# A change to a kernel

A Trainium2 kernel in raw Bass. Each change is traced through the code before it is run; then its result is given, and at the end why.

## The inputs

The reference program's inputs, by name, type and shape:

~~~text
L0_attn_x: float32 [4, 1024, 128]
L0_attn_Wq: float32 [128, 1024]
L0_attn_bq: float32 [1024]
L0_attn_Wk: float32 [128, 1024]
L0_attn_bk: float32 [1024]
L0_attn_Wv: float32 [128, 1024]
L0_attn_bv: float32 [1024]
L0_attn_Wo: float32 [1024, 128]
L0_attn_bo: float32 [128]
L0_ffn_gate_w: float32 [8, 128]
L0_ffn_expert_bias: float32 [8]
L0_ffn_w_up: float32 [8, 512, 128]
L0_ffn_w_down: float32 [8, 128, 512]
~~~

## The kernel

This version passes the check below. Parts that the changes do not touch are left out, as marked.

~~~python
from contextlib import ExitStack
import numpy as np
import concourse.bass as bass
# ... lines 4 to 17 stand in the diff
H, DH = 16, 64
HD = H * DH
NHP = HD // P
VZ = DH + 1
# ... lines 22 to 24 left out
F32, F16, BF16 = mybir.dt.float32, mybir.dt.float16, mybir.dt.bfloat16
I32, U32 = mybir.dt.int32, mybir.dt.uint32
ALU = mybir.AluOpType
ACT = mybir.ActivationFunctionType
AX_X = mybir.AxisListType.X
# ... lines 30 to 33 left out
FEATURE = 2.0 ** -14
BIAS_ONE = 2.0 ** 11
XSCALE = 4096.0
W_UP, W_DOWN, W_QKV, W_OUT = range(4)
def constants():
# ... lines 39 to 41 left out
    trig_rows = np.concatenate([np.tile(cos, (DH, 1)), np.tile(sin, (DH, 1))], 0)
    trig_cols = np.stack([cos.reshape(-1, P).T, sin.reshape(-1, P).T], 1).astype(f)
    trig_cols = np.repeat(trig_cols[:, :, :, None], 2, 3)
# ... lines 45 to 51 stand in the diff
        "c_trig_rows": trig_rows,
# ... lines 53 to 56 left out
        "c_rank": np.tile(np.arange(E, 0, -1, dtype=f), (P, 1)),
# ... lines 58 to 62 left out
def build(nc, d):
    with ExitStack() as ctx:
        def sb(name, shape, dt=F32):
            return ctx.enter_context(nc.sbuf_tensor(name, shape, dt))
# ... lines 67 to 69 left out
        xnh = sb("xnh", [P, NTILE, D])
# ... lines 71 to 88 left out
        rank = sb("rank", [P, E])
# ... lines 90 to 105 left out
        logits = sb("logits", [P, NTILE, E])
        gw = sb("gw", [P, NTILE, E])
# ... lines 108 to 133 stand in the diff
        var4 = sb("var4", [P, TPB])
# ... lines 135 to 144 left out
        xn_new = sb("xn_new", [P, TPB, D])
# ... lines 146 to 149 left out
        def carve(arena):
            at = [0]
            def take(n, dt=F32):
                words = n * mybir.dt.size(dt) // 4
                view = arena[:, at[0]:at[0] + words]
                at[0] += words
                assert at[0] <= arena.shape[1], at[0]
                return view if dt == F32 else view.bitcast(dt)
            return take
        take = carve(arena_c)
        h32 = [take(PAIR * BLK) for _ in range(2)]
        h_hi = [take(PAIR * BLK, F16) for _ in range(4)]
# ... lines 162 to 168 stand in the diff
        take = carve(arena_b)
        xs_in = [take(2 * 2 * D, F16).rearrange("p (s f) -> p s f", s=2) for _ in range(3)]
        xs_T = [take(2 * 2 * P, F16) for _ in range(2)]
        y_sb = [take(2 * D).rearrange("p (s f) -> p s f", s=2) for _ in range(3)]
        yg = [take(TPB * 2 * D).rearrange("p (t s f) -> p t s f", t=TPB, s=2) for _ in range(2)]
        take = carve(arena_a)
# ... lines 175 to 178 left out
        take = carve(arena_b)
# ... lines 180 to 183 left out
        take = carve(arena_c)
# ... lines 185 to 193 left out
        bank = [ctx.enter_context(nc.psum_tensor(f"bank{i}", [P, 2, BLK], F32)) for i in range(4)]
# ... lines 195 to 198 left out
        ps_tr = bank[3][:, 1, :]
# ... lines 200 to 209 left out
        const_ready = sem("const_ready")
        first_stats, first_mean, first_var, first_rstd, first_norm, first_tr, first_hi = (
            sem(f"first_{n}") for n in "stats mean var rstd norm tr hi".split())
# ... lines 213 to 220 left out
        gate_mm, gate_read = sem("gate_mm"), sem("gate_read")
        gate_step, gate_exp, gate_in = sem("gate_step"), sem("gate_exp"), sem("gate_in")
        mask_ready, route_mm, route_step, route_read, route_done = (
            sem(n) for n in "mask_ready route_mm route_step route_read route_done".split())
        xhl_hi, xhl_lo = sem("xhl_hi"), sem("xhl_lo")
        xs_zero = [sem("xs_zero0"), sem("xs_zero1")]
        scat = [sem("scat0"), sem("scat1")]
        in_xs = [sem(f"in_xs{i}") for i in range(3)]
        out_ys = [sem(f"out_ys{i}") for i in range(3)]
# ... lines 230 to 249 left out
        HALF = NTILE // 2
        TPI = 8
        def first_ln_stats(v, half):
            v.wait_ge(in_x[half], 16)
# ... lines 254 to 256 left out
            v.wait_ge(first_stats, half + 1)
# ... lines 258 to 260 left out
            v.wait_ge(first_mean, half + 1)
# ... lines 262 to 264 left out
        def first_ln_power(g, half):
            g.wait_ge(first_var, half + 1)
# ... lines 267 to 269 left out
        def first_ln_apply(v, half):
            v.wait_ge(first_rstd, half + 1)
            with v.Fori(half * HALF // TPI, (half + 1) * HALF // TPI) as i:
                for t in range(TPI):
# ... lines 274 to 278 left out
                    if t % TPB == TPB - 1:
                        op.then_inc(first_norm, 1)
        def first_transpose(pe):
            pe.wait_ge(in_const, 16 * len(small))
            for n in range(NBLK):
                pe.wait_ge(first_norm, n + 1)
# ... lines 285 to 293 left out
        def first_copy(act):
            for n in range(NBLK):
                act.wait_ge(first_tr, n + 1)
                nc.scalar.activation(first_xT32[n], ps_first[n], ACT.Copy, scale=XSCALE).then_inc(first_hi, 1)
        def first_logits(v):
            for n in range(NBLK):
                v.wait_ge(gate_mm, n + 1)
                read_logits(v, n, ps_first[n], 2.0 / XSCALE)
        def read_logits(v, n, ps, scale=2.0):
# ... lines 303 to 313 stand in the diff
            for t in range(TPB):
# ... lines 315 to 321 left out
            nc.vector.tensor_scalar(var4[:], mv[:, :, 1], LN_EPS, 4.0, ALU.add, ALU.mult).then_inc(ln_var, 1)
        def ln_power(g, r, n):
            g.wait_ge(ln_var, turn(r, n) + 1)
            nc.gpsimd.tensor_tensor(rstdh[:], var4[:], minus_half[:, 0:TPB], ALU.pow).then_inc(ln_rstd, 1)
# ... lines 326 to 337 left out
        def ln_copy(act, r, n):
# ... lines 339 to 343 left out
                    act.wait_ge(ln_lo, n_was + 2)
# ... lines 345 to 352 stand in the diff
        def ln_low(v, n):
            v.wait_ge(ln_hi, turn(0, n) + 2)
# ... lines 355 to 364 stand in the diff
            for t in range(TPB):
                i = nc.tensor.matmul(ps_tr[:, t * E:(t + 1) * E], xT32[:, t * P:(t + 1) * P], gate_sb[:],
                                     start=True, stop=True)
            i.then_inc(gate_mm, 1)
        def gate_logits(v, r, n):
            v.wait_ge(gate_mm, r * NBLK + n + 1)
            read_logits(v, n, ps_tr)
        GATE_BEFORE = (0, 1, 3, 5, 7, 9, 11, 13, 15, 17)
# ... lines 373 to 381 stand in the diff
                step[0] += 1
                v.wait_ge(gate_step, step[0])
# ... lines 384 to 392 stand in the diff
                v.wait_ge(gate_exp, i + 1)
                then(nc.vector.tensor_reduce(col(0), gw_, AX_X, ALU.add))
                then(nc.vector.reciprocal(col(1), col(0)))
# ... lines 396 to 413 left out
            elif j == 8:
                then(nc.vector.scalar_tensor_tensor(col(5), col(2), GATE_EPS, col(4), ALU.add, ALU.add))
                then(nc.vector.reciprocal(col(5), col(5)))
            else:
                then(nc.vector.scalar_tensor_tensor(w12[:, 0, tiles], col(2), s_y[:, 0:1], col(5), ALU.mult, ALU.mult))
# ... lines 419 to 491 stand in the diff
            for t in tiles:
# ... lines 493 to 519 stand in the diff
        def finish_power(g, q):
            g.wait_ge(f["fin_var"], q + 1)
            nc.gpsimd.tensor_tensor(frstdh[:], fvar4[:], minus_half[:, 0:TPB], ALU.pow).then_inc(f["fin_rstd"], 1)
        def combine(v, q):
# ... lines 524 to 545 left out
            nc.vector.tensor_scalar(fvar4[:], fmv[:, :, 1], LN_EPS, 4.0, ALU.add, ALU.mult).then_inc(f["fin_var"], 1)
        def finish_apply(v, q):
            tiles = slice((q % 8) * TPB, (q % 8 + 1) * TPB)
            v.wait_ge(f["fin_rstd"], q + 1)
            for t in range(TPB):
                i = nc.vector.tensor_scalar(zt[:, t, :], zt[:, t, :], fmv[:, t, 0:1], frstdh[:, t:t + 1],
# ... lines 552 to 562 stand in the diff
                if G:
                    pe.wait_ge(f["x_copied"], G)
                for part in range(2):
                    for s in range(2):
                        at = (2 * part + s) * P
                        i = nc.tensor.transpose(ps_x[:, at:at + P], xs_in[G % 3][:, s, part * D:(part + 1) * D], ident_h[:])
                i.then_inc(f["x_tr"], 1)
            def expert_at(packs, p):
                at = ((packs[p // 8] >> (3 * (p % 8))) & 7) * I
# ... lines 572 to 584 left out
            def down(G, at_e):
                pe.wait_ge(f["lo_done"], G + 1)
                if G > 1:
                    pe.wait_ge(f["y_used"], G - 1)
# ... lines 589 to 598 left out
            if k == 0:
                route_product(pe, 0)
                route_product(pe, 1)
                pe.wait_ge(w_dn_ready, 1)
            else:
# ... lines 604 to 621 stand in the diff
                    if k and i % 2 == 0:
# ... lines 623 to 626 left out
                        if p == 10:
                            pe.wait_ge(gate_read, 2 * NBLK)
# ... lines 629 to 637 stand in the diff
                        nc.scalar.activation(h32[G % 2], ps_pre[G % 2][:, :, :].rearrange("p c t -> p (c t)"), ACT.Gelu,
                                             scale=s_pre[:, 0:1]).then_inc(f["gelu_done"], 1)
                        act.wait_ge(f["gelu_done"], G + 1)
                        if G > 3:
# ... lines 642 to 648 stand in the diff
                            ln_copy(act, 1, NBLK - 1)
                        if p == 5:
                            gating_exp(act, 3)
        def ffn_dve(v, k):
            def copy_in(G):
                v.wait_ge(f["x_tr"], G + 1)
                if G > 1:
                    v.wait_ge(f["up_done"], G - 1)
                nc.vector.tensor_copy(xs_T[G % 2], ps_x).then_inc(f["x_copied"], 1)
# ... lines 658 to 661 left out
            def take_y(G):
                v.wait_ge(f["down_done"], G + 1)
                if G > 2:
# ... lines 665 to 679 stand in the diff
                            v.wait_ge(a["att_x"], NBLK)
# ... lines 681 to 687 left out
                        if 6 <= p < 9:
                            for j in range(3 * (p - 6) + 1, 3 * (p - 6) + 4):
# ... lines 690 to 751 stand in the diff
                if G > 2:
                    sp.wait_ge(f["x_tr"], G - 2)
# ... lines 754 to 760 stand in the diff
            for i in (2 * k, 2 * k + 1):
                if i % 2 == 0:
# ... lines 763 to 776 stand in the diff
                    sp.wait_ge(f["fin_x"], 8 + n + 1)
                    tiles = slice(n * TPB, (n + 1) * TPB)
                    sp.dma_start(rows[:, tiles, :], x_tok[:, tiles, :]).then_inc(out_done, 16)
# ... lines 780 to 787 left out
        def project_q(pe, n, hp, s, js=range(3)):
# ... lines 789 to 814 left out
        def rest_of_v(pe, hp, s):
            pe.wait_ge(a["v_hi_done"], s + 1)
            nc.tensor.matmul(ps_pj[(5 * hp + 4) % 2].rearrange("p (c f) -> p c f", f=DH), minus_i[:], v_hi[:, :, 0:DH],
                             start=False, stop=True, skip_group_check=True).then_inc(a["v_rest"], 1)
        def attention_pe(pe):
            pe.wait_ge(w_att_ready, 1)
            pe.wait_ge(ln_lo, 2)
            project_q(pe, 0, 0, 0)
            project_tok(pe, 0, 0, 0, 0)
            project_tok(pe, 0, 0, 0, 1)
# ... lines 825 to 838 left out
            def step_body(n, hp):
# ... lines 840 to 852 left out
                for h in range(2):
                    for c in range(TPB):
                        at = 2 * c + h
# ... lines 856 to 864 left out
                if hp:
                    if hp == 5 and n:
# ... lines 867 to 879 stand in the diff
                    project_tok(pe, n, hp + 1, s + 1, 0)
# ... lines 881 to 885 left out
                for h in range(2):
                    for c in range(TPB):
                        at = h * BLK + c * P
# ... lines 889 to 893 left out
                for h in range(2):
                    for c in range(TPB):
                        at, z = h * BLK + c * P, (2 * c + h) * VZ
# ... lines 897 to 919 left out
                if hp == 5:
# ... lines 921 to 930 stand in the diff
                    for hp in range(NHP):
# ... lines 932 to 934 left out
        def attention_act(act):
# ... lines 936 to 943 left out
            def high(dst, src, ready, value, done, scale=1.0):
                act.wait_ge(ready, value)
                nc.scalar.activation(dst, src, ACT.Copy, scale=scale).then_inc(done, 1)
# ... lines 947 to 951 left out
            def v_low(hp, s):
                act.wait_ge(a["v_rest"], s + 1)
                nc.scalar.activation(v_lo[:, :, 0:DH], ps_pj[(5 * hp + 4) % 2].rearrange("p (c f) -> p c f", f=DH), ACT.Copy,
                                     scale=FEATURE).then_inc(a["v_lo_done"], 1)
            def q_high(s):
                high(q_hi, arena_a[:, 0:2 * BLK], a["q_trig_done"], s + 1, a["q_hi_done"])
            def copy_out(s):
                act.wait_ge(a["otr_done"], s + 1)
                nc.scalar.activation(oT[:, 0:BLK], ps_tr, ACT.Copy).then_inc(a["ot_copied"], 1)
            def ahead(n, hp, do):
                if hp < NHP - 1:
                    do(hp + 1)
                else:
# ... lines 965 to 971 stand in the diff
            v_high(0, 0)
            q_high(0)
            v_low(0, 0)
            for b in range(B):
                for u in range(UPB):
                    n = b * UPB + u
                    for hp in range(NHP):
# ... lines 979 to 985 left out
                        nc.scalar.activation(s_hi[:, 2 * VZ:], s_pref, ACT.Copy).then_inc(a["s_hi_done"], 1)
# ... lines 987 to 992 left out
                        ahead(n, hp, lambda to: k_high(s + 1))
# ... lines 994 to 1004 stand in the diff
                                ln_copy(act, 1, n - 1)
            copy_out(last_step(NBLK - 1))
        def attention_dve(v):
# ... lines 1008 to 1015 left out
            def k_low(s):
                v.wait_ge(a["k_hi_done"], s + 1)
                nc.vector.tensor_tensor(k_lo, k_trig, k_hi, ALU.subtract).then_inc(a["k_lo_done"], 1)
# ... lines 1019 to 1028 left out
            def step_body(n, u, hp):
# ... lines 1030 to 1048 left out
                nc.vector.tensor_tensor(probs_lo, probs, probs_hi, ALU.subtract).then_inc(a["probs_lo_done"], 1)
# ... lines 1050 to 1067 left out
            def beside(n, hp):
# ... lines 1069 to 1071 left out
                        ln_stats(v, 1, n - 1)
# ... lines 1073 to 1079 stand in the diff
                    if hp == 3:
                        finish_apply(v, late)
                    if hp == 4:
                        v.wait_ge(f["fin_x"], late + 1)
# ... lines 1084 to 1095 stand in the diff
            k_features(0, 0, 0)
# ... lines 1097 to 1113 left out
        def add_attention(v, n):
            x = x_tok[:, bass.ds(n * TPB, TPB), :].rearrange("p t d -> p (t d)")
            v.wait_ge(a["op_done"], NHP * n + NHP)
            nc.vector.scalar_tensor_tensor(x, ps_op, s_att[:, 0:1], x, ALU.mult, ALU.add).then_inc(a["att_sum"], 1)
        def attention_pool(g):
# ... lines 1119 to 1131 left out
            for b in range(B):
                for u in range(UPB):
                    n = b * UPB + u
                    for hp in range(NHP):
# ... lines 1136 to 1150 left out
                                add_bias(n - 1)
# ... lines 1152 to 1166 stand in the diff
            i = nc.vector.tensor_reduce(largest[:, col:col + 1], src, AX_X, ALU.max, apply_absolute_value=True)
# ... lines 1168 to 1177 left out
        def power_of_two(v, col, src):
            at = slice(col, col + 1)
# ... lines 1180 to 1196 left out
        def expert_weights_high(act, k):
            hi, raw, col = ((wup_hi[:], arena_a[:], W_UP), (flat_dn_hi, arena_b[:], W_DOWN))[k]
            act.wait_ge(scale_ready, k + 1)
            nc.scalar.activation(hi, raw, ACT.Copy, scale=s_w[:, col:col + 1]).then_inc(split_hi, 1)
        def expert_weights_low(v, col):
            hi, lo, raw, ready = ((wup_hi[:], wup_lo[:], arena_a[:], w_up_ready),
                                  (flat_dn_hi, flat_dn_lo, arena_b[:], w_dn_ready))[col]
            v.wait_ge(split_hi, col + 1)
            nc.vector.scalar_tensor_tensor(lo, raw, s_w[:, col:col + 1], hi, ALU.mult, ALU.subtract).then_inc(ready, 1)
# ... lines 1206 to 1268 left out
        def _(sp):
# ... lines 1270 to 1281 left out
            for j, name in enumerate(("wq", "wk", "wv", "wo")):
                sp.dma_start(arena_a[:, j * HD:(j + 1) * HD], d[name]).then_inc(in_att, 16)
            ffn_sync(sp, 0)
            ffn_sync(sp, 1)
            sp.wait_ge(out_done, 16 * NBLK)
# ... lines 1287 to 1320 left out
        def _(v):
# ... lines 1322 to 1331 left out
            v.wait_ge(in_const, 16 * len(small))
# ... lines 1333 to 1343 stand in the diff
            for i in range(2):
# ... lines 1345 to 1356 left out
        def _(pe):
            first_transpose(pe)
            pe.wait_ge(const_ready, 1)
            pe.wait_ge(gate_read, NBLK)
# ... lines 1361 to 1364 left out
def kernel(L0_attn_x, L0_attn_Wq, L0_attn_bq, L0_attn_Wk, L0_attn_bk, L0_attn_Wv, L0_attn_bv, L0_attn_Wo, L0_attn_bo,
# ... lines 1366 to 1383 left out
    arrays = {n: np.ascontiguousarray(v) for n, v in arrays.items()}
    nc = bacc.Bacc("TRN2", target_bir_lowering=False, num_devices=1)
# ... lines 1386 to 1392 stand in the diff
    return r.results[0]["out_x"].reshape(B, T, D)
~~~

## The check

Each version is built for the chip and then run in the instruction-level simulator with its race detector on. The run must end, and the outputs must be finite and agree with the reference within bounds. A version can fail by a data race, a semaphore race, a deadlock, NaN or inf, wrong values, a read of memory that it has not written, or a refusal by the build. The simulator fills memory that was never written with NaN and refuses most reads of bytes that still belong to an earlier tile.

## Change 1, to the kernel above

~~~diff
--- before.py
+++ after.py
@@ -4,14 +4,20 @@
 from concourse import mybir
 P = 128
 B, T, D = 4, 1024, 128
+E, I, TOPK = 8, 512, 2
 NTOK = B * T
 NTILE = NTOK // P
 TPB = 4
 BLK = TPB * P
 NBLK = NTOK // BLK
-E, I, TOPK = 8, 512, 2
 CH = I // P
-SLOTS, NPAIR, NTABLE = 24 * 2 * P, 23, 24
+SEG_BLOCKS = (3, 5, 5, 3)
+SEG_TILES = tuple(TPB * n for n in SEG_BLOCKS)
+SEG_START = (0, SEG_TILES[0], 0, SEG_TILES[2])
+SEG_END = (3, 8, 13, 16)
+PAIRS = tuple(n + E - 1 for n in SEG_TILES)
+FIRST_PAIR = (0, PAIRS[0], PAIRS[0] + PAIRS[1], sum(PAIRS[:3]), sum(PAIRS))
+SLOTS, NTABLE, WIDEST = 28 * 2 * P, 32, max(SEG_TILES)
 PAIR = 2
 NP = CH // PAIR
 NPB = E * NP
@@ -45,7 +51,7 @@
     i, j = np.arange(P)[None, :], np.arange(P)[:, None]
     decay = np.where(j <= i, np.cos(np.pi / (2.0 * T) * (i - j)), 0.0).astype(f)
     slot_tile = np.tile((np.arange(NTABLE) * 2 * P).astype(f), (P, 1))
-    keep = np.tile((np.arange(E * NTILE // 2) % (NTILE // 2) != 0).astype(f), (P, 1))
+    keep = np.concatenate([np.tile((np.arange(E * n) % n != 0).astype(f), (P, 1)) for n in SEG_TILES[:2]], 1)
     digit = np.tile((8.0 ** (np.arange(NTABLE) % 8)).astype(f), (P, 1))
     below = (np.arange(P)[:, None] < np.arange(P)[None, :]).astype(f)
     return {
@@ -108,26 +114,26 @@
         gt = sb("gt", [P, NTILE, E])
         gsel = sb("gsel", [P, NTILE, E])
         gcol = sb("gcol", [P, 6, NTILE])
-        xhl = sb("xhl", [P, 2, NTILE // 2, 2 * D], F16)
+        xhl = sb("xhl", [P, NTILE, 2 * D], F16)
         w12 = sb("w12", [P, 2, NTILE])
         below_b, ones_b = sb("below_b", [P, P], BF16), sb("ones_b", [P, P], BF16)
-        slot_tile = sb("slot_tile", [P, NTABLE])
-        keep = sb("keep", [P, E, NTILE // 2])
+        route_raw = sb("route_raw", [P, 2 * NTABLE + E * NTILE + P])[:]
+        slot_tile, keep, below, digit = (route_raw[:, at:at + n] for at, n in (
+            (0, NTABLE), (NTABLE, E * NTILE), (NTABLE + E * NTILE, P), (NTABLE + E * NTILE + P, NTABLE)))
         ones8 = sb("ones8", [P, E])
-        rt_mask = sb("rt_mask", [P, E, NTILE // 2], BF16)
-        rt_tot = sb("rt_tot", [P, E, NTILE // 2])
-        rt_incl = sb("rt_incl", [P, E, NTILE // 2])
-        rt_base = sb("rt_base", [P, E, NTILE // 2])
-        rt_prod = sb("rt_prod", [P, NTILE // 2, E])
+        rt_mask_w = sb("rt_mask", [P, E * WIDEST], BF16)
+        rt_tot_w = sb("rt_tot", [P, E * WIDEST])
+        rt_incl_w = sb("rt_incl", [P, E * WIDEST])
+        rt_base_w = sb("rt_base", [P, E * WIDEST])
+        rt_prod_w = sb("rt_prod", [P, E * WIDEST])
         rt_int = sb("rt_int", [P, E], I32)
         rt_pad, rt_end = sb("rt_pad", [P, E]), sb("rt_end", [P, E])
         arena_wide = sb("rt_reached", [P, NTABLE, E])[:]
-        rt_slot = sb("rt_slot", [P, 2, NTILE // 2])
+        rt_slot_w = sb("rt_slot", [P, 2, WIDEST])
         rt_tile = sb("rt_tile", [P, NTABLE])
-        slot_idx = sb("slot_idx", [P, 2, 2, NTILE // 2], U32)
-        tile_e = sb("tile_e", [P, 2, 3], I32)
-        rt_pack = sb("rt_pack", [P, 3])
-        digit = sb("digit", [P, NTABLE])
+        slot_idx = sb("slot_idx", [P, 2, 2, WIDEST], U32)
+        tile_e = sb("tile_e", [P, 2, NTABLE // 8], I32)
+        rt_pack = sb("rt_pack", [P, NTABLE // 8])
         zt = sb("zt", [P, TPB, D])
         st6 = sb("st6", [P, TPB, 6])
         mv = sb("mv", [P, TPB, 2])
@@ -162,7 +168,6 @@
         h_lo = [take(PAIR * BLK, F16) for _ in range(4)]
         take = carve(arena_c)
         first_xT32 = [take(BLK) for _ in range(NBLK)]
-        route_raw = take(2 * NTABLE + E * NTILE // 2 + P)
         bk_row, bv_row = take(HD), take(HD)
         bias_part = take(HD, F16)
         zeros = take(8 * P, F16)
@@ -303,11 +308,14 @@
             nc.vector.scalar_tensor_tensor(
                 logits[:, bass.ds(n * TPB, TPB), :], ps[:, 0:TPB * E].rearrange("p (t e) -> p t e", t=TPB), scale,
                 gbias[:].unsqueeze(1).to_broadcast([P, TPB, E]), ALU.mult, ALU.add).then_inc(gate_read, 1)
-        EARLY = NBLK // 2
+        EARLY = SEG_BLOCKS[0]
+        LATE = NBLK - EARLY
+        def seg_tiles(i):
+            return slice(SEG_START[i], SEG_START[i] + SEG_TILES[i])
         LN_ORDER = [(0, n) for n in range(EARLY)]
-        for n in range(EARLY):
+        for n in range(LATE):
             LN_ORDER += [(1, n), (0, EARLY + n)]
-        LN_ORDER += [(1, n) for n in range(EARLY, NBLK)]
+        LN_ORDER += [(1, n) for n in range(LATE, NBLK)]
         def turn(r, n):
             return LN_ORDER.index((r, n))
         def ln_stats(v, r, n):
@@ -345,8 +353,7 @@
             act.wait_ge(ln_tr, turn(r, n) + 1)
             nc.scalar.activation(xT32[:], ps_tr, ACT.Copy)
             if r:
-                half, at = divmod(n, NBLK // 2)
-                nc.scalar.activation(xhl[:, half, at * TPB:(at + 1) * TPB, 0:D], xn_new[:], ACT.Copy, scale=XSCALE)
+                nc.scalar.activation(xhl[:, n * TPB:(n + 1) * TPB, 0:D], xn_new[:], ACT.Copy, scale=XSCALE)
                 nc.scalar.activation(xnh[:, n * TPB:(n + 1) * TPB, :], xn_new[:], ACT.Copy).then_inc(ln_hi, 1)
             else:
                 nc.scalar.activation(xT_hi[:, blk_cols(n)], ps_tr, ACT.Copy, scale=XSCALE).then_inc(ln_hi, 1)
@@ -355,10 +362,9 @@
             nc.vector.scalar_tensor_tensor(xT_lo[:, blk_cols(n)], xT32[:], XSCALE, xT_hi[:, blk_cols(n)],
                                            ALU.mult, ALU.subtract).then_inc(ln_lo, 1)
         def ln_split(v, n):
-            half, at = divmod(n, NBLK // 2)
-            tiles = slice(at * TPB, (at + 1) * TPB)
+            tiles = slice(n * TPB, (n + 1) * TPB)
             v.wait_ge(ln_hi, turn(1, n) + 2)
-            nc.vector.scalar_tensor_tensor(xhl[:, half, tiles, D:2 * D], xn_new[:], XSCALE, xhl[:, half, tiles, 0:D],
+            nc.vector.scalar_tensor_tensor(xhl[:, tiles, D:2 * D], xn_new[:], XSCALE, xhl[:, tiles, 0:D],
                                            ALU.mult, ALU.subtract).then_inc(xhl_lo, 1)
         def gate_product(pe, n):
             pe.wait_ge(ln_hi, turn(1, n) + 2)
@@ -373,9 +379,9 @@
         GATE_STEPS = 19
         GATE_PIECES = 10
         def gating(v, i, j):
-            tiles = slice((i % 2) * HALF, (i % 2 + 1) * HALF)
+            tiles, width = seg_tiles(i), SEG_TILES[i]
             lg, gw_, gt_, gs = logits[:, tiles, :], gw[:, tiles, :], gt[:, tiles, :], gsel[:, tiles, :]
-            ranks = rank[:].unsqueeze(1).to_broadcast([P, HALF, E])
+            ranks = rank[:].unsqueeze(1).to_broadcast([P, width, E])
             step = [GATE_STEPS * i + GATE_BEFORE[j]]
             def then(ins):
                 ins.then_inc(gate_step, 1)
@@ -384,9 +390,9 @@
             def col(c):
                 return gcol[:, c, tiles]
             def wide(c):
-                return col(c).unsqueeze(2).to_broadcast([P, HALF, E])
+                return col(c).unsqueeze(2).to_broadcast([P, width, E])
             if j == 0:
-                v.wait_ge(gate_read, NBLK // 2 * (i + 1))
+                v.wait_ge(gate_read, SEG_END[i])
                 then(nc.vector.tensor_reduce(col(0), lg, AX_X, ALU.max))
                 nc.vector.tensor_tensor(gt_, lg, wide(0), ALU.subtract).then_inc(gate_in, 1)
             elif j == 1:
@@ -419,73 +425,80 @@
                 then(nc.vector.scalar_tensor_tensor(w12[:, 1, tiles], col(4), s_y[:, 0:1], col(5), ALU.mult, ALU.mult))
                 if i:
                     v.wait_ge(route_mm, i)
-                nc.vector.tensor_tensor(rt_mask[:].rearrange("p e t -> p t e"), gs, gt_, ALU.add
+                nc.vector.tensor_tensor(rt_mask_w[:, 0:E * width].rearrange("p (e t) -> p t e", e=E), gs, gt_, ALU.add
                                         ).then_inc(mask_ready, 1)
             assert step[0] == GATE_STEPS * i + (GATE_BEFORE + (GATE_STEPS,))[j + 1], (j, step[0])
         def gating_exp(act, i):
-            tiles = slice((i % 2) * HALF, (i % 2 + 1) * HALF)
+            tiles = seg_tiles(i)
             act.wait_ge(gate_in, i + 1)
             nc.scalar.activation(gw[:, tiles, :], gt[:, tiles, :], ACT.Exp).then_inc(gate_exp, 1)
         def route_product(pe, i):
             pe.wait_ge(mask_ready, i + 1)
             if i:
                 pe.wait_ge(route_read, i)
-            mask = rt_mask[:].rearrange("p e t -> p (e t)")
-            nc.tensor.matmul(ps_tr[:, 0:P], below_b[:], mask, start=True, stop=True)
-            nc.tensor.matmul(ps_tr[:, P:2 * P], ones_b[:], mask, start=True, stop=True).then_inc(route_mm, 1)
+            width = E * SEG_TILES[i]
+            mask = rt_mask_w[:, 0:width]
+            nc.tensor.matmul(ps_tr[:, 0:width], below_b[:], mask, start=True, stop=True)
+            nc.tensor.matmul(ps_tr[:, width:2 * width], ones_b[:], mask, start=True, stop=True).then_inc(route_mm, 1)
         ROUTE_STEPS = 16
         def route(v, i):
-            half = i % 2
-            tiles = slice(half * HALF, (half + 1) * HALF)
+            half, tiles, count = i % 2, seg_tiles(i), SEG_TILES[i]
+            width = E * count
+            rt_tot, rt_incl, rt_base = (w[:, 0:width].rearrange("p (e t) -> p e t", e=E)
+                                        for w in (rt_tot_w, rt_incl_w, rt_base_w))
+            rt_prod = rt_prod_w[:, 0:width].rearrange("p (t e) -> p t e", e=E)
+            rt_slot = rt_slot_w[:, :, 0:count]
+            keep_at = half * E * SEG_TILES[0] if i < 2 else (1 - half) * E * SEG_TILES[0]
+            kept = keep[:, keep_at:keep_at + width]
             step = [ROUTE_STEPS * i]
             def then(ins):
                 ins.then_inc(route_step, 1)
                 step[0] += 1
                 v.wait_ge(route_step, step[0])
             def flat(t3):
-                return t3[:].rearrange("p e t -> p (e t)")
+                return t3.rearrange("p e t -> p (e t)")
             v.wait_ge(route_mm, i + 1)
-            then(nc.vector.tensor_copy(flat(rt_tot), ps_tr[:, P:2 * P]))
-            then(nc.vector.tensor_tensor_scan(flat(rt_incl), flat(keep), flat(rt_tot), 0.0, ALU.mult, ALU.add))
-            nc.vector.tensor_scalar(rt_int[:], rt_incl[:, :, HALF - 1], float(2 * P - 1), None, ALU.add)
-            nc.vector.tensor_tensor(flat(rt_base), flat(rt_incl), ps_tr[:, 0:P], ALU.add).then_inc(route_read, 1)
+            then(nc.vector.tensor_copy(flat(rt_tot), ps_tr[:, width:2 * width]))
+            then(nc.vector.tensor_tensor_scan(flat(rt_incl), kept, flat(rt_tot), 0.0, ALU.mult, ALU.add))
+            nc.vector.tensor_scalar(rt_int[:], rt_incl[:, :, count - 1], float(2 * P - 1), None, ALU.add)
+            nc.vector.tensor_tensor(flat(rt_base), flat(rt_incl), ps_tr[:, 0:width], ALU.add).then_inc(route_read, 1)
             v.wait_ge(route_read, i + 1)
             nc.vector.tensor_tensor(flat(rt_base), flat(rt_base), flat(rt_tot), ALU.subtract)
             then(nc.vector.tensor_scalar(rt_int[:], rt_int[:], 0x0FFFFF00, None, ALU.bitwise_and))
             then(nc.vector.tensor_copy(rt_pad[:], rt_int[:]))
             then(nc.vector.tensor_tensor_scan(rt_end[:], ones8[:], rt_pad[:], 0.0, ALU.mult, ALU.add))
             then(nc.vector.tensor_tensor(rt_pad[:], rt_end[:], rt_pad[:], ALU.subtract))
-            then(nc.vector.tensor_tensor(rt_base[:], rt_base[:], rt_pad[:].unsqueeze(2).to_broadcast([P, E, HALF]),
+            then(nc.vector.tensor_tensor(rt_base, rt_base, rt_pad[:].unsqueeze(2).to_broadcast([P, E, count]),
                                          ALU.add))
             for choice, picked in enumerate((gsel, gt)):
-                then(nc.vector.tensor_tensor(rt_prod[:], picked[:, tiles, :], rt_base[:].rearrange("p e t -> p t e"),
+                then(nc.vector.tensor_tensor(rt_prod, picked[:, tiles, :], rt_base.rearrange("p e t -> p t e"),
                                              ALU.mult))
-                then(nc.vector.tensor_reduce(rt_slot[:, choice, :], rt_prod[:], AX_X, ALU.add))
-            then(nc.vector.tensor_copy(slot_idx[:, half, :, :], rt_slot[:]))
+                then(nc.vector.tensor_reduce(rt_slot[:, choice, :], rt_prod, AX_X, ALU.add))
+            then(nc.vector.tensor_copy(slot_idx[:, half, :, 0:count], rt_slot))
             reached = arena_wide
-            then(nc.vector.tensor_tensor(reached, slot_tile[:].unsqueeze(2).to_broadcast([P, NTABLE, E]),
+            then(nc.vector.tensor_tensor(reached, slot_tile.unsqueeze(2).to_broadcast([P, NTABLE, E]),
                                          rt_end[:].unsqueeze(1).to_broadcast([P, NTABLE, E]), ALU.is_ge))
             then(nc.vector.tensor_reduce(rt_tile[:], reached, AX_X, ALU.add))
-            then(nc.vector.scalar_tensor_tensor(rt_tile[:], rt_tile[:], float(E - 1), digit[:], ALU.min, ALU.mult))
+            then(nc.vector.scalar_tensor_tensor(rt_tile[:], rt_tile[:], float(E - 1), digit, ALU.min, ALU.mult))
             then(nc.vector.tensor_reduce(rt_pack[:], rt_tile[:].rearrange("p (g u) -> p g u", u=8), AX_X, ALU.add))
             nc.vector.tensor_copy(tile_e[:, half, :], rt_pack[:]).then_inc(route_done, 1)
             assert step[0] == ROUTE_STEPS * (i + 1), step[0]
         def stored(g, slot):
             return 16 * len([x for x in range(g) if x % 3 == slot])
         def split_high(act, i):
-            half = i % 2
-            act.wait_ge(first_norm, (NBLK // 2) * (half + 1))
-            nc.scalar.activation(xhl[:, half, :, 0:D], xnh[:, half * HALF:(half + 1) * HALF, :], ACT.Copy, scale=XSCALE
+            tiles = seg_tiles(i)
+            act.wait_ge(first_norm, SEG_END[i])
+            nc.scalar.activation(xhl[:, tiles, 0:D], xnh[:, tiles, :], ACT.Copy, scale=XSCALE
                                  ).then_inc(xhl_hi, 1)
         def split_low(v, i):
-            half = i % 2
+            tiles = seg_tiles(i)
             v.wait_ge(xhl_hi, i + 1)
-            nc.vector.scalar_tensor_tensor(xhl[:, half, :, D:2 * D], xnh[:, half * HALF:(half + 1) * HALF, :], XSCALE,
-                                           xhl[:, half, :, 0:D], ALU.mult, ALU.subtract).then_inc(xhl_lo, 1)
+            nc.vector.scalar_tensor_tensor(xhl[:, tiles, D:2 * D], xnh[:, tiles, :], XSCALE,
+                                           xhl[:, tiles, 0:D], ALU.mult, ALU.subtract).then_inc(xhl_lo, 1)
         def scatter(g, i, tiles):
             half, k = i % 2, i // 2
             if tiles[0] == 0:
-                g.wait_ge(xhl_lo, (1, 2, 2 + NBLK // 2, 2 + NBLK)[i])
+                g.wait_ge(xhl_lo, (1, 2, 2 + SEG_BLOCKS[2], 2 + NBLK)[i])
                 g.wait_ge(route_done, i + 1)
                 if k == 0:
                     g.wait_ge(xs_zero[half], 16)
@@ -493,27 +506,30 @@
                 for choice in range(2):
                     nc.gpsimd.indirect_dma_start(
                         d["xs"][half], bass.IndirectOffsetOnAxis(slot_idx[:, half, choice, t:t + 1], axis=0),
-                        xhl[:, half, t, :], None).then_inc(scat[half], 16)
+                        xhl[:, SEG_START[i] + t, :], None).then_inc(scat[half], 16)
         def add_input(g, i):
-            tiles = slice((i % 2) * HALF, (i % 2 + 1) * HALF)
+            tiles = seg_tiles(i)
             nc.gpsimd.tensor_tensor(x_tok[:, tiles, :], x_tok[:, tiles, :], xnh[:, tiles, :], ALU.add
                                     ).then_inc(f["x_sum"], 1)
+        def seg_of(q):
+            return len([end for end in SEG_END if end <= q])
         def rows_of(q):
             if EARLY <= q < NBLK:
-                late = xhl[:, 1, :, :].rearrange("p (b t) f -> p b (t f)", b=2)[:, q % 2, :].bitcast(F32)
+                late = xhl[:, NTILE // 2:NTILE, :].rearrange("p (b t) f -> p b (t f)", b=2)[:, q % 2, :].bitcast(F32)
                 return late.rearrange("p (t s f) -> p t s f", t=TPB, s=2)
             return yg[q % 2]
         def gather(g, q, parts=range(2 * TPB)):
-            i, half = q // 4, (q // 4) % 2
+            i = seg_of(q)
+            half, first = i % 2, SEG_END[i] - SEG_BLOCKS[i]
             if 0 in parts:
-                if q % 4 == 0:
+                if q == first:
                     for slot in range(3):
-                        g.wait_ge(out_ys[slot], stored(NPAIR * (i + 1), slot))
+                        g.wait_ge(out_ys[slot], stored(FIRST_PAIR[i + 1], slot))
                 if q > 1:
                     g.wait_ge(f["comb_done"], q - 1)
             for part in parts:
                 t, choice = divmod(part, 2)
-                at = (q % 4) * TPB + t
+                at = (q - first) * TPB + t
                 nc.gpsimd.indirect_dma_start(
                     rows_of(q)[:, t, choice, :], None, d["ys"][half],
                     bass.IndirectOffsetOnAxis(slot_idx[:, half, choice, at:at + 1], axis=0)).then_inc(gath[q % 2], 16)
@@ -552,11 +568,11 @@
                                             ALU.subtract, ALU.mult)
             i.then_inc(f["fin_z"], 1)
             v.wait_ge(f["fin_z"], q + 1)
-            v.wait_ge(f["x_sum"], q // 4 + 1)
+            v.wait_ge(f["x_sum"], seg_of(q) + 1)
             nc.vector.tensor_tensor(x_tok[:, tiles, :], x_tok[:, tiles, :], zt[:], ALU.add).then_inc(f["fin_x"], 1)
-        def spread(p, lag):
-            return p >= lag and (p - lag) % 4 == 0 and (p - lag) // 4 < NBLK // 2
-        PAIRS_AND_MORE = NPAIR + 8
+        def spread(p, lag, i):
+            return p >= lag and (p - lag) % 4 == 0 and (p - lag) // 4 < SEG_BLOCKS[i - 1]
+        MORE = 8
         def ffn_pe(pe, k):
             def turn_in(G):
                 pe.wait_ge(in_xs[G % 3], 16 * (G // 3 + 1))
@@ -604,18 +620,18 @@
                 pe.wait_ge(route_read, 3)
             for i in (2 * k, 2 * k + 1):
                 pe.wait_ge(route_done, i + 1)
-                packs = [pe.value_load(tile_e[0:1, i % 2, g:g + 1], min_val=0, max_val=2 ** 24 - 1) for g in range(3)]
-                turn_in(NPAIR * i)
-                turn_in(NPAIR * i + 1)
-                for p in range(PAIRS_AND_MORE if i % 2 else NPAIR + 2):
-                    G = NPAIR * i + p
-                    if p < NPAIR:
+                packs = [pe.value_load(tile_e[0:1, i % 2, g:g + 1], min_val=0, max_val=2 ** 24 - 1) for g in range(NTABLE // 8)]
+                turn_in(FIRST_PAIR[i])
+                turn_in(FIRST_PAIR[i] + 1)
+                for p in range(PAIRS[i] + (MORE if i % 2 else 2)):
+                    G = FIRST_PAIR[i] + p
+                    if p < PAIRS[i]:
                         up(G, expert_at(packs, p))
-                    if 2 <= p < NPAIR + 2:
+                    if 2 <= p < PAIRS[i] + 2:
                         down(G - 2, expert_at(packs, p - 2))
-                    if p < NPAIR - 2:
+                    if p < PAIRS[i] - 2:
                         turn_in(G + 2)
-                    if k == 0 and i % 2 and spread(p, 14):
+                    if k == 0 and i % 2 and spread(p, 14, i):
                         if p == 14:
                             pe.wait_ge(route_read, 2)
                         ln_transpose(pe, 0, (p - 14) // 4)
@@ -629,9 +645,9 @@
                             route_product(pe, 3)
         def ffn_act(act, k):
             for i in (2 * k, 2 * k + 1):
-                for p in range(PAIRS_AND_MORE if i % 2 else NPAIR):
-                    G = NPAIR * i + p
-                    if p < NPAIR:
+                for p in range(PAIRS[i] + (MORE if i % 2 else 0)):
+                    G = FIRST_PAIR[i] + p
+                    if p < PAIRS[i]:
                         act.wait_ge(f["up_done"], G + 1)
                         if G > 1:
                             act.wait_ge(f["lo_done"], G - 1)
@@ -642,7 +658,7 @@
                             act.wait_ge(f["down_done"], G - 3)
                         nc.scalar.activation(h_hi[G % 4], h32[G % 2], ACT.Copy, scale=s_h[:, 0:1]
                                              ).then_inc(f["hi_act"], 1)
-                    if k == 0 and i % 2 and spread(p, 14):
+                    if k == 0 and i % 2 and spread(p, 14, i):
                         ln_copy(act, 0, (p - 14) // 4)
                     if k and i % 2 == 0:
                         if p == 2:
@@ -665,15 +681,15 @@
                     v.wait_ge(out_ys[G % 3], 16 * (G // 3))
                 nc.vector.tensor_copy(y_sb[G % 3].rearrange("p s f -> p (s f)"), ps_y[G % 2]).then_inc(f["y_used"], 1)
             for i in (2 * k, 2 * k + 1):
-                copy_in(NPAIR * i)
-                copy_in(NPAIR * i + 1)
-                for p in range(PAIRS_AND_MORE if i % 2 else NPAIR + 2):
-                    G, q = NPAIR * i + p, 4 * (i - 1)
-                    if 2 <= p < NPAIR + 2:
+                copy_in(FIRST_PAIR[i])
+                copy_in(FIRST_PAIR[i] + 1)
+                for p in range(PAIRS[i] + (MORE if i % 2 else 2)):
+                    G, q = FIRST_PAIR[i] + p, 4 * (i - 1)
+                    if 2 <= p < PAIRS[i] + 2:
                         take_y(G - 2)
-                    if p < NPAIR - 2:
+                    if p < PAIRS[i] - 2:
                         copy_in(G + 2)
-                    if p < NPAIR:
+                    if p < PAIRS[i]:
                         low(G)
                     if k and i % 2 == 0:
                         if p == 0:
@@ -690,62 +706,59 @@
                                 gating(v, 3, j)
                         if p == 10:
                             route(v, 3)
-                    if i % 2 and spread(p, 9):
+                    if i % 2 and spread(p, 9, i):
                         b = (p - 9) // 4
                         finish_apply(v, q + b)
                         if k == 0:
                             v.wait_ge(f["fin_x"], q + b + 1)
                             ln_stats(v, 0, b)
-                    if i % 2 and spread(p, 6):
+                    if i % 2 and spread(p, 6, i):
                         combine(v, q + (p - 6) // 4)
-                    if i % 2 and k == 0 and spread(p, 12):
+                    if i % 2 and k == 0 and spread(p, 12, i):
                         ln_apply(v, 0, (p - 12) // 4)
-                    if i % 2 and k == 0 and spread(p, 15):
+                    if i % 2 and k == 0 and spread(p, 15, i):
                         ln_low(v, (p - 15) // 4)
             if k:
-                for q in range(NBLK + EARLY, 2 * NBLK):
+                for q in range(SEG_END[2], SEG_END[3]):
                     combine(v, q)
                     finish_apply(v, q)
         def ffn_pool(g, k):
-            def finishing(q, power, norm):
-                gather(g, q)
-                if power is not None:
-                    finish_power(g, power)
-                if k == 0 and norm is not None:
-                    ln_power(g, 0, norm % 8)
             if k == 0:
                 scatter(g, 0, range(0, 10))
                 reduce_largest(g, 2, 9, 2)
-                scatter(g, 0, range(10, HALF))
-                scatter(g, 1, range(0, HALF))
+                scatter(g, 0, range(10, SEG_TILES[0]))
+                scatter(g, 1, range(0, SEG_TILES[1]))
                 add_input(g, 0)
                 add_input(g, 1)
+                gather(g, 0)
+                for q in range(1, EARLY):
+                    gather(g, q)
+                    finish_power(g, q - 1)
+                    if q > 1:
+                        ln_power(g, 0, q - 2)
+                ln_power(g, 0, EARLY - 2)
+                finish_power(g, EARLY - 1)
+                ln_power(g, 0, EARLY - 1)
             else:
                 ln_power(g, 1, NBLK - 1)
                 add_input(g, 2)
-                scatter(g, 3, range(0, HALF))
+                scatter(g, 3, range(0, SEG_TILES[3]))
                 add_input(g, 3)
-            q = 8 * k
-            finishing(q, None, None)
-            finishing(q + 1, q, None)
-            finishing(q + 2, q + 1, q)
-            finishing(q + 3, q + 2, q + 1)
-            for b in (2, 3):
-                if b == 3:
-                    finish_power(g, q + 3)
-                if k == 0:
-                    ln_power(g, 0, b)
-            if k:
-                finishing(q + 4, None, None)
-                finishing(q + 5, q + 4, None)
-                finishing(q + 6, q + 5, None)
-                finishing(q + 7, q + 6, None)
-                finish_power(g, q + 7)
+                for i in (2, 3):
+                    first = SEG_END[i] - SEG_BLOCKS[i]
+                    gather(g, first)
+                    for q in range(first + 1, SEG_END[i]):
+                        gather(g, q)
+                        finish_power(g, q - 1)
+                    finish_power(g, SEG_END[i] - 1)
         def ffn_sync(sp, k):
+            def place(G):
+                i = len([first for first in FIRST_PAIR[1:] if first <= G])
+                return i, G - FIRST_PAIR[i]
             def load(G):
-                i, p = divmod(G, NPAIR)
+                i, p = place(G)
                 if p == 0:
-                    sp.wait_ge(scat[i % 2], 16 * 2 * HALF * (k + 1))
+                    sp.wait_ge(scat[i % 2], 16 * 2 * (SEG_TILES[i] if i < 2 else NTILE))
                     if i == 2:
                         sp.wait_ge(a["sc_done"], NHP * NBLK)
                         sp.wait_ge(a["q_trig_done"], NHP * NBLK)
@@ -754,7 +767,7 @@
                 rows = d["xs"][i % 2][2 * P * p:2 * P * (p + 1), :]
                 sp.dma_start(xs_in[G % 3], rows.rearrange("(s p) f -> p s f", p=P)).then_inc(in_xs[G % 3], 16)
             def store(G):
-                i, p = divmod(G, NPAIR)
+                i, p = place(G)
                 sp.wait_ge(f["y_used"], G + 1)
                 rows = d["ys"][i % 2][2 * P * p:2 * P * (p + 1), :]
                 sp.dma_start(rows.rearrange("(s p) f -> p s f", p=P), y_sb[G % 3]).then_inc(out_ys[G % 3], 16)
@@ -763,14 +776,14 @@
                     if k == 0:
                         sp.wait_ge(w_dn_ready, 1)
                     for p in range(3):
-                        load(NPAIR * i + p)
-                for p in range(NPAIR + 3):
-                    if p + 3 < NPAIR:
-                        load(NPAIR * i + p + 3)
-                    elif i % 2 == 0 and p < NPAIR:
-                        load(NPAIR * (i + 1) + p + 3 - NPAIR)
+                        load(FIRST_PAIR[i] + p)
+                for p in range(PAIRS[i] + 3):
+                    if p + 3 < PAIRS[i]:
+                        load(FIRST_PAIR[i] + p + 3)
+                    elif i % 2 == 0 and p < PAIRS[i]:
+                        load(FIRST_PAIR[i] + p + 3)
                     if p >= 3:
-                        store(NPAIR * i + p - 3)
+                        store(FIRST_PAIR[i] + p - 3)
             if k:
                 rows = d["out"].rearrange("(t p) d -> p t d", p=P)
                 for n in range(NBLK):
@@ -867,13 +880,13 @@
                         pe.wait_ge(ln_hi, turn(1, n - 1) + 2)
                     if hp == 6:
                         pe.wait_ge(gate_read, NBLK + n)
+                    if n == 6 and hp == 4:
+                        pe.wait_ge(route_read, 3)
                     transpose_out(s - 1)
                 else:
                     if n > 0:
-                        if 1 < n <= EARLY + 1:
+                        if 1 < n <= LATE + 1:
                             pe.wait_ge(ln_hi, turn(0, EARLY + n - 2) + 2)
-                        if n == 6:
-                            pe.wait_ge(route_read, 3)
                         transpose_out(last_step(n - 1))
                 if hp < NHP - 1:
                     project_q(pe, n, hp + 1, s + 1, (2,))
@@ -921,10 +934,10 @@
                     if n > 0:
                         gate_product(pe, n - 1)
                 if hp == 7:
-                    if 0 < n <= EARLY:
+                    if 0 < n <= LATE:
                         ln_transpose(pe, 0, EARLY + n - 1)
-                    if n == 5:
-                        route_product(pe, 2)
+                if n == 6 and hp == 3:
+                    route_product(pe, 2)
             for b in range(B):
                 for u in range(UPB):
                     n = b * UPB + u
@@ -965,7 +978,7 @@
                     if n < NBLK - 1:
                         do(0)
             for slot in range(3):
-                act.wait_ge(out_ys[slot], stored(2 * NPAIR, slot))
+                act.wait_ge(out_ys[slot], stored(FIRST_PAIR[2], slot))
             relu_q(0, 0, range(3))
             k_high(0)
             act.wait_ge(a["s_zero"], 1)
@@ -994,11 +1007,10 @@
                         ahead(n, hp, lambda to: v_high(to, s + 1))
                         ahead(n, hp, lambda to: q_high(s + 1))
                         ahead(n, hp, lambda to: v_low(to, s + 1))
-                        if hp == 0:
-                            if n == 5:
-                                gating_exp(act, 2)
+                        if n == 5 and hp == 6:
+                            gating_exp(act, 2)
                         if hp == 7:
-                            if 0 < n <= EARLY:
+                            if 0 < n <= LATE:
                                 ln_copy(act, 0, EARLY + n - 1)
                         if hp == 4:
                             if n > 0:
@@ -1073,7 +1085,7 @@
                 if hp == 2:
                     if n > 0:
                         ln_apply(v, 1, n - 1)
-                if 0 < n <= EARLY:
+                if 0 < n <= LATE:
                     late = EARLY + n - 1
                     if hp == 0:
                         combine(v, late)
@@ -1084,12 +1096,14 @@
                         ln_stats(v, 0, late)
                     if hp == 6:
                         ln_apply(v, 0, late)
-                if 1 < n <= EARLY + 1 and hp == 0:
+                if 1 < n <= LATE + 1 and hp == 0:
                     ln_low(v, EARLY + n - 2)
-                if n == 5:
-                    for j in ((0,), (), (1, 2), (3, 4), (5, 6), (7,), (8,), (9,))[hp]:
+                if n == 5 and hp == 6:
+                    gating(v, 2, 0)
+                if n == 6 and hp < 4:
+                    for j in ((1, 2), (3, 4, 5), (6, 7), (8, 9))[hp]:
                         gating(v, 2, j)
-                if n == 6 and hp == 0:
+                if n == 6 and hp == 4:
                     route(v, 2)
             nc.vector.memset(v_hi[:, :, DH:VZ], ONE)
             nc.vector.memset(v_lo[:, :, DH:VZ], 0.0).then_inc(a["s_zero"], 1)
@@ -1152,15 +1166,15 @@
                         if hp == 1:
                             if n > 0:
                                 ln_power(g, 1, n - 1)
-                        if n < EARLY:
+                        if n < LATE:
                             gather(g, EARLY + n, (hp,))
-                        if 0 < n <= EARLY and hp == 1:
+                        if 0 < n <= LATE and hp == 1:
                             finish_power(g, EARLY + n - 1)
-                        if 0 < n <= EARLY and hp == 4:
+                        if 0 < n <= LATE and hp == 4:
                             ln_power(g, 0, EARLY + n - 1)
-                        at = 8 * (n - 6) + hp - 1
-                        if at >= 0:
-                            scatter(g, 2, (at + 1,) if at else (0, 1))
+                        at = 2 * (NHP * (n - 6) + hp - 5)
+                        if 0 <= at < SEG_TILES[2]:
+                            scatter(g, 2, range(at, min(at + 2, SEG_TILES[2])))
             add_bias(NBLK - 1)
         TINY = float(2.0 ** -99)
         def largest_of(v, col, src, last=False):
@@ -1333,11 +1347,7 @@
             v.wait_ge(zeroed, 2)
             nc.vector.tensor_copy(ident_h[:], ident[:])
             nc.vector.tensor_scalar(minus_i[:], ident[:], -1.0 / FEATURE, None, ALU.mult)
-            at = NTABLE
-            nc.vector.tensor_copy(slot_tile[:], route_raw[:, 0:at])
-            nc.vector.tensor_copy(keep[:].rearrange("p e t -> p (e t)"), route_raw[:, at:at + E * NTILE // 2])
-            nc.vector.tensor_copy(below_b[:], route_raw[:, at + E * NTILE // 2:at + E * NTILE // 2 + P])
-            nc.vector.tensor_copy(digit[:], route_raw[:, at + E * NTILE // 2 + P:]).then_inc(const_ready, 1)
+            nc.vector.tensor_copy(below_b[:], below).then_inc(const_ready, 1)
             v.wait_ge(const_ready, 1)
             first_logits(v)
             scale_down(v)
@@ -1386,7 +1396,7 @@
     d = {n: nc.dram_tensor(f"in_{n}", v.shape, mybir.dt.from_np(v.dtype), kind="ExternalInput").ap()
          for n, v in arrays.items()}
     d["xs"] = [nc.dram_tensor(f"xs{i}", (SLOTS, 2 * D), F16, kind="Internal").ap() for i in range(2)]
-    d["ys"] = [nc.dram_tensor(f"ys{i}", (NPAIR * 2 * P, D), F32, kind="Internal").ap() for i in range(2)]
+    d["ys"] = [nc.dram_tensor(f"ys{i}", (max(PAIRS) * 2 * P, D), F32, kind="Internal").ap() for i in range(2)]
     d["out"] = nc.dram_tensor("out_x", (NTOK, D), F32, kind="ExternalOutput").ap()
     build(nc, d)
     r = run_bass_kernel_spmd(nc, [{f"in_{n}": v for n, v in arrays.items()}], core_ids=[0])
~~~

### Trace

1. Hunks in order.
   - Globals: `SEG_BLOCKS=(3,5,5,3)`, `SEG_TILES=(12,20,20,12)`, `SEG_START=(0,12,0,20)`, `SEG_END=(3,8,13,16)`, `PAIRS=(19,27,27,19)`, `FIRST_PAIR=(0,19,46,73,92)`, `SLOTS=7168`, `NTABLE=32`, `WIDEST=20`.
   - `keep` becomes two patterns.
   - SBUF: `xhl` is indexed by tile; `route_raw` becomes its own tensor with four views; the `rt_*` tensors widen; `tile_e` and `rt_pack` go to 4 words.
   - arena_c: `route_raw` leaves.
   - `EARLY=3`, `LATE=5`, new `LN_ORDER`; `ln_copy`, `ln_split`, `gating`, `route`, `split_*`, `scatter`, `add_input`, `rows_of`, `gather` go by segment.
   - FFN loops on PE, ACT, DVE, Pool and SP: counts and semaphore targets.
   - Attention: gating 2, route 2, scatter 2 and the late gathers move.
   - Constants copy shrinks; `ys` is sized by `max(PAIRS)`.

2. Capacity. Segment 0 has 12·128·2 = 3072 assignments, or 12 pairs of 256 slots. Rounding eight experts up adds at most 7, giving 19. Segment 1 gives 27. `SLOTS` holds 28 pairs and `ys` 27. `packs[p // 8]` at p=26 is entry 3 of four. Eight octal digits sum to at most 2^24-1, exact in fp32 and equal to `max_val`. Closed.

3. `keep`. The raw width is 32+256+128+32 = 448, and 96+160 fills the 256. `keep_at`: i=0 gives 0 with width 96; i=1 gives 96 with 160; i=2 gives 96 with 160; i=3 gives 0 with 96. All match. The old copies fixed the order slot_tile, keep, below, digit, and the new views keep it. The load's line is left out; the old copies read the same name after `v.wait_ge(in_const, 16 * len(small))`, and the only later readers of the views are DVE instructions.

4. Space. New bytes: 1792 for `route_raw`, 64 for the mask, 512 for four fp32 work tensors, 256 for reached, 32 slot, 32 tile, 64 index, 12 pack; 704 go. Net growth is about 2.0 KiB per partition; the total cannot be formed because other allocations are left out.

5. arena_c overlap. `first_xT32` takes words 0..4096. `bk_row` moves from 4400 to 4096 and `bv_row` from 5424 to 5120, ending at 6144; `bias_part` is 6144..6656 and `zeros` 6656..7168. The `h_lo` views fill 4096..6144. Does a new alias appear? The bias rows overlapped `h_lo` before too, and `bias_part` and `zeros` stay above 6144. Attention views at lines 185-193 are left out, but `zeros` is consumed before `g.wait_ge(xs_zero[half], 16)`.

6. PSUM. `ps_tr` is one 512-column bank; the products use 0:160 and 160:320. Each is a one-matmul group, so the second clearing the bits leaves the first's data: the Trainium skill's PSUM page says `first_mm` clears bits and not data. `route` reads both ranges before `route_read`. Fits.

7. Shapes. `rt_mask_w[:, 0:E * width]` splits into e,t and permutes to t,e, matching `gs`. `rt_incl[:, :, count - 1]` is [P,8]. `slot_idx[:, half, :, 0:count]` and `rt_slot` are both [P,2,count]. In `rows_of`, 16 tiles split in two give 2048 F16, or 1024 F32 = 4·2·128. Legal.

8. SP. i=0 preloads 0..2; p=16 issues load(19), which `place` turns into (1,0), waiting scat[1] at 16·40. i=2 waits 16·64 on scat[0] (12+20 tiles), i=3 the same on scat[1]. Stores end at p=PAIRS+2 with pair PAIRS-1. Could load(73) block scatter 3? It comes at p=24 of i=2, while `route(v, 3)` runs at p=10 and needs only earlier stores.

9. Pool and DVE, k=0. Combines 0,1,2 come at p=6,10,14; applies at 9,13,17; `ln_apply` at 12,16,20; `ln_low` at 15,19,23; i=1 runs to p=34. Pool: gather 0, gather 1, power 0, gather 2 (comb_done 1), power 1, ln_power 0, ln_power 1, power 2, ln_power 2. Power 1 needs combine 1 at p=10, before `ln_apply` 0 at p=12. `ln_power` 1 needs stats at p=13, while combine 2 at p=14 needs only gather 2. No cycle.

10. k=1. `q = 4 * (i - 1)` looks like a leftover constant; it gives 0 for i=1 and 8 for i=3, exactly the first block of the preceding segment pair's layer. `spread` yields 5 blocks; the last apply is p=25, with i=3 running to p=26. The tail covers 13..15. gather(14) waits comb_done 13, met by q=12; power 13 follows, then apply 13. Closed.

11. Late gathers. Attention n=0..4 gathers q=3..7 into xhl tiles 16..31 (odd q in 24..31). Buffer reuse at q=5 waits comb_done 4, so q=3 has been read. q=3 first waits all stores through pair 45, which depend on loads after scatter 1, so its source reads are over. Can `ln_copy(1, n)` overwrite an ungathered row? Block 4 writes tiles 16..19 at n=5, hp=4, after `ln_apply(1,4)` at hp 2 on DVE; tile 16..23's last reader, q=6, was combined at n=4. Blocks 6 and 7 write 24..31 later than combine 7 at n=5, hp=0.

12. LN order. The sequence is (0,0..2), then (1,0),(0,3) … (1,4),(0,7), then (1,5..7). Step n makes (1,n-1) at hp 1 and (0,n+2) at hp 4, for n=1..5. `ln_low` for block n+2 falls at step n+1, hp 0, before block n+2 is projected at the end of step n+1. PE's ln_hi wait at n=6 reaches (0,7).

13. Moved gating 2. `gating(v, 2, 0)` at (5,6) waits gate_read 13. Gate product 4 is at n=5, hp 5, and PE at hp 6 waits `gate_read, NBLK + n` = 13 before its transpose. Does `gate_logits` precede this DVE point? Its call is in left-out lines, so its position relative to `beside(5,6)` stays unproved. ACT's exp is at (5,6), and j=1 follows at (6,0). Pieces (1,2),(3,4,5),(6,7),(8,9) cover 1..9 once.

14. Route 2. The mask comes at (6,3), PE's product at the end of step 3, DVE's route at (6,4), and `pe.wait_ge(route_read, 3)` at (6,4) before `transpose_out(s - 1)`. This keeps the relation of product, route and wait over one step boundary that the old (5,7)/(6,0) placement had, at the same place in the step. `ln_transpose(1,5)` at hp 4 comes after the wait, and n=5 hp 7 now holds only `ln_transpose(0,7)`. The w12 overwrite for tiles 0..19 happens at n=6, after combine 7 at n=5 on the same engine. The inner bodies of these steps are left out; no printed line closes a cycle.

15. Scatter 2. `at = 2 * (8*(n-6) + hp - 5)` is 0 at (6,5), 4 at (6,7), 6 at (7,0), 18 at (7,6), then 20 is rejected: 20 tiles, once each. It waits xhl_lo 7 = 2+5 and route_done 3, set in (6,4). Writes to xhl then concern blocks 5..7, tiles 20..31, disjoint from 0..19. `add_input(g, 2)` touches xnh blocks 0..4, covered by the same xhl_lo 7.

16. Weighing. No printed line yields a fault. What stays open is the SBUF total (about 2 KiB more) and the hidden place of `gate_logits` against step 13, where a wrong order would hang. The riskiest new access is the gather into `xhl` tiles 16..31 beside layer-1 writes; `if 0 < n <= LATE:` with `combine(v, late)` at hp 0 closes it. The forecast is that the version passes.

Verdict before the run: it passes the check (chance of passing: 77 in 100).

### Result

The version failed with a data race.

~~~text
PsumBankConflict: PSUM bank conflict (core 0): PE WRITE(bank2) and the earlier DVE READ(bank2) both use PSUM bank 5, partitions 0-31, and nothing orders them: the earlier instruction is DVE instruction #499 and engine PE is only synchronized with DVE instructions through #498.
Prior Instruction I-5582 : DVE TensorCopy wait:S[out_ys2]>=224 out=[dt.float32@arena_b_set+1792:[[4096, 128], [1, 256]]] in=[dt.float32@bank2_set+512:[[1024, 128], [1, 256]]]  update:S[y_used]++1
Current Instruction I-13294 :  PE Matmult out=[dt.float32@bank2_set+512:[[1024, 128], [1, 512]]] in=[dt.float16@xT_hi_set:[[4096, 128], [1, 512]], dt.float16@wq_hi_set+128:[[2048, 128], [1, 128]]] start_tensor_calc=True stop_tensor_calc=False tile_size=(128, 128) tile_position=(0, 0) 
~~~

## Trying a fix

The DVE read is `take_y(44)`: its `out_ys2` wait of 224 is 16 · 14, and 44 = 3 · 14 + 2. It copies 256 columns at `bank2_set+512`. The PE write, with `xT_hi_set` and `wq_hi_set`, is a q projection of the attention, likely `project_q(pe, 0, 0, 0)`. With 23 pairs, `take_y(45)` fell at p=24, just before `ln_apply` 3, whose result `ln_transpose` 3 awaited at p=26. `SEG_BLOCKS = (3, 5, 5, 3)` ends `ln_apply` at p=20 and moves `take_y(44)` and `take_y(45)` to p=27 and p=28. PE's last printed DVE wait, `lo_done` 46, reaches only `low(45)` at p=26; `ln_lo` 2 is older. PE must await all 46 copies. One `y_used` wait before the first projection covers both `ps_y` buffers. No other printed place shows this slip.

~~~diff
--- before.py
+++ after.py
@@ -832,4 +832,5 @@
         def attention_pe(pe):
             pe.wait_ge(w_att_ready, 1)
+            pe.wait_ge(f["y_used"], FIRST_PAIR[2])
             pe.wait_ge(ln_lo, 2)
             project_q(pe, 0, 0, 0)
~~~

`y_used` reaches `FIRST_PAIR[2]` = 46 with `take_y(45)`, so both last reads precede the projection. The DVE needs only `down(45)` and earlier stores for it, which need nothing from attention. Increment 47 follows PE's later `down(46)`, so the count cannot race, and no space is added. The remaining risk is a second fault that this one hid: the left-out place of `gate_logits` beside gating 2, or a left-out view. That keeps the chance moderate. Chance of passing: 71 in 100.

The patched version passed the check.

The run confirms that one wait for `y_used` 46 orders the bank's reads before the projection, and shows no second fault behind it, the `gate_logits` order included; nothing ran on a chip. The patch cures the fault and keeps the whole change. It gives up the overlap of the first projection with `take_y(44)` and `take_y(45)`. That `ln_transpose` 3 "awaited" `ln_apply` 3 rests on left-out lines and is likely, not shown.

## Why change 1 failed

The rule is in the message and on the Trainium skill's PSUM page: a TensorE write and a VectorE read in one bank and quadrant must not overlap. The old protection was indirect. DVE runs in order, so a PE wait for the fourth `ln_apply` likely covered the last `take_y` too; with three blocks spread, no such wait comes late enough. On a chip an overlap raises `PSUM_COLLISION` and gives wrong data, and an early matmul would overwrite the unread result. Not run there.

The trace in hindsight. Step 9 listed the right trips (`ln_apply` at 12, 16, 20 and `ln_low` at 15, 19, 23, with i=1 running to p=34) but used them only to look for a cycle. It never set them beside the last `take_y` at p=28. Step 6 asked about PSUM only for `ps_tr` and its accumulation bits. No step visited the handover from `ffn_pe` to `attention_pe`.

The assumption was that PE still reached attention behind DVE's last FFN read. Printed code gives no such order: the last `down` waits for `lo_done` 46 and `y_used` 44, both raised before `take_y(44)`, and attention opens with `w_att_ready` and `ln_lo` 2. The waits in left-out lines could not be checked by reading, but the message says that PE is synchronized with DVE only through the instruction before that copy. Most of the bank assignments are left out, so the shared bank could not be read off before the run, but the lack of a printed wait for the last copies could.

Step 16 therefore named the wrong riskiest access, and its list of what stays open left out this handover. The `gate_logits` order left open in step 13 is untouched by the patched version, whose run met no hang there.

To carry over. When a change alters how many pipelined side tasks run beside a loop, compare the trip of the last side task with the trip of the loop's last PSUM read. A later phase that reuses the bank may have been ordered only through that side task.
